# A change to a kernel

A Trainium2 kernel in raw Bass. Each change is traced through the code before it is run; then its result is given, and at the end why.

## The inputs

From the reference program:

~~~python
kernel_name = 'mk_seq_postln_d1_jaxref_r4_0025b4'
~~~

The reference program's inputs, by name, type and shape:

~~~text
L0_attn_tokens: float32 [8, 1024, 256]
L0_attn_qkv_w: float32 [768, 256]
L0_attn_qkv_b: float32 [768]
L0_attn_out_w: float32 [256, 256]
L0_attn_out_b: float32 [256]
L0_ffn_w_gate: float32 [704, 256]
L0_ffn_w_up: float32 [704, 256]
L0_ffn_w_down: float32 [256, 704]
~~~

## The kernel

This version passes the check below. Parts that the changes do not touch are left out, as marked.

~~~python
from contextlib import ExitStack
import concourse.bass as bass
from concourse import mybir
ALU = mybir.AluOpType
ACT = mybir.ActivationFunctionType
AX_X = mybir.AxisListType.X
F32 = mybir.dt.float32
F16 = mybir.dt.float16
BF16 = mybir.dt.bfloat16
F32R = mybir.dt.float32r
P = 128
FP4_BLOCK = 16
BELOW = 1.0 - 2.0 ** -24
STEP_SCALE = 2.0 ** 22
STEP_FLOOR = STEP_SCALE * (1.0 + 2.0 ** -7)
QK_SCALE = 1024.0
LN_EPS = 1e-5
def attention_and_fp4_ffn(nc, x, xT, qkv_wT, qkv_b, out_wT, out_b, gate_up_w, down_w,
                          rope_cos, rope_sin, identity, out):
    D, TOKENS = xT.shape
    HD = 16
    SEQ = rope_cos.shape[1] // HD * P
    H = D // HD
    I = down_w.shape[1]
    DC = D // P
    IC = -(-I // P)
    HALF = I // 2
    KB = SEQ // P
    TILES = TOKENS // P
    PAIRS = H // 2
    GH = 4
    NQ = 512
    QT = NQ // P
    QH = SEQ // NQ
    UNITS = TILES
    GROUPS = H // GH
    assert GROUPS * QH == KB and TOKENS // SEQ * KB == UNITS and KB // QH == QT == GROUPS
    QN = 4 * HD
    NB_I, NB_D = I // FP4_BLOCK, D // FP4_BLOCK
    GU_TILES = 2 * I // P
    W_TILES = GU_TILES + DC
    SM_SCALE = float(HD) ** -0.5 / QK_SCALE ** 2
    K_BASE = H * 4 * HD
    QK_SHIFT = K_BASE + HD
    ATTN = KB
    C0 = ATTN + QT
    C1, CQ, C2, C3, C4 = (C0 + k for k in (1, 2, 3, 4, 5))
    STEPS = UNITS + C4
    W_PLAN = {ATTN: [None, 0]} | {ATTN + k: [2 * k - 1, 2 * k] for k in range(1, W_TILES // 2 + 1)}
    W_LAST = max(W_PLAN)
    assert W_TILES % 2 == 1 and W_LAST < C2
    def item(u, lag, n=UNITS):
        return u - lag if 0 <= u - lag < n else None
    with ExitStack() as ctx:
        def sb(name, shape, dt=F32):
            return ctx.enter_context(nc.sbuf_tensor(name, shape, dt))
        def sem(name):
            return ctx.enter_context(nc.semaphore(name))
        ident = sb("ident", [P, P])
        wqkv_hi, wqkv_lo = sb("wqkv_hi", [P, DC, 3 * D], F32R), sb("wqkv_lo", [P, DC, 3 * D], F32R)
        wout = sb("wout", [P, DC, D])
        wgu_hi = sb("wgu_hi", [P, DC, 2 * I], F32R)
        wgu_lo = sb("wgu_lo", [P, DC, 2 * I], F32R)
        wdn_hi = sb("wdn_hi", [P, IC, D], F32R)
        wdn_lo = sb("wdn_lo", [P, IC, D], F32R)
        qkvb = sb("qkvb", [P, 3 * D])
        outb = sb("outb", [P, D])
# ... lines 68 to 84 left out
        VROW = H * (HD + 1) + HD - 1
        vbuf = sb("vbuf", [P, 2 * KB, VROW])
        prob = sb("prob", [P, 3, GH, NQ])
        osb = sb("osb", [P, NQ])
        sums = sb("sums", [P, 2, GH * NQ // P])
        xb = sb("xb", [P, D])
        oraw = sb("oraw", [P, DC, P])
        osum = sb("osum", [P, DC, P])
        onT = sb("onT", [P, DC, P])
        x1 = sb("x1", [P, 4, D])
        xqT_hi, xqT_lo = sb("xqT_hi", [P, DC, P], F32R), sb("xqT_lo", [P, DC, P], F32R)
        h = sb("h", [P, 2, IC * P])
        hqT_hi, hqT_lo = sb("hqT_hi", [P, IC, P], F32R), sb("hqT_lo", [P, IC, P], F32R)
        y2 = sb("y2", [P, 2, D])
        x_am, x_sc = sb("x_am", [P, NB_D]), sb("x_sc", [P, NB_D])
        x_v, x_e = sb("x_v", [P, D]), sb("x_e", [P, D], BF16)
        h_am, h_sc = sb("h_am", [P, NB_I]), sb("h_sc", [P, NB_I])
        h_v, h_e = sb("h_v", [P, I]), sb("h_e", [P, I], BF16)
        carrier = sb("carrier", [P, 1])
# ... lines 104 to 112 left out
        scores = ctx.enter_context(nc.psum_tensor("scores", [P, 2, 2, NQ], F32))
        pv = ctx.enter_context(nc.psum_tensor("pv", [P, NQ], F32))
        bank = [ctx.enter_context(nc.psum_tensor(f"bank{i}", [P, 512], F32)) for i in range(3)]
        BA, BB, BC = bank
        oS = nc.dram_tensor("attn_outT", [TOKENS // SEQ * H * 2 * HD, SEQ], F32).ap()
        rS = nc.dram_tensor("inverse_sums", [TOKENS // SEQ * H, SEQ], F32).ap()
        QUANT = ["reduce", "scale", "inverse", "v", "t", "r", "out"]
        ORDER = {
# ... lines 121 to 128 left out
            "act_exp": [f"e{j}{p}" for j in range(KB) for p in range(2)],
            "act_post": ["osb"],
            "act_xe": ["e"], "act_he": ["e"], "act_we": ["e"],
            "act_xqT": ["hi"], "act_gate": ["t0", "t1"], "act_hT": ["a", "b"],
            "vec_xs": ["lo"], "vec_qk": ["qk"], "vec_v": ["v"], "rot_s": ["rot_s"], "ssq": ["ssq"],
            "vec_norm": ["norm"],
            "vec_sums": ["recip"], "vec_c0": ["onT"],
            "vec_c1": ["y", "stats", "aggr"],
            "vec_xn": ["norm"], "vec_xq": QUANT, "vec_xqT": ["lo"],
            "vec_gate": ["s0", "h0", "s1", "h1"],
            "vec_hq": QUANT, "vec_hT": ["a", "b"],
            "vec_c4": ["y", "stats", "aggr", "out"],
            "vec_w": QUANT, "vec_wg": ["hi", "lo"], "vec_wd": ["hi_a", "hi_b", "a", "b"],
            "rot_c": ["rot_c"], "rot": ["rot"], "lo": ["lo_k", "lo_q"],
            "pool_rn": ["clamp", "rnorm"],
            "pool_xb": ["xb"],
            "pool_c1": ["veps", "rstd"], "pool_c4": ["veps", "rstd"],
        }
        S = {name: sem(name) for name in ORDER}
        def wait(eng, name, step, i):
            if 0 <= i:
                eng.wait_ge(S[name], len(ORDER[name]) * i + ORDER[name].index(step) + 1)
        d_wqkv = sem("d_wqkv")
        d_bias, d_table, d_late = sem("d_bias"), sem("d_table"), sem("d_late")
# ... lines 153 to 162 left out
        su_vec, su_act, su_pool = sem("su_vec"), sem("su_act"), sem("su_pool")
        N_LATE = 3
        N_SU_POOL = 3
        N_ORAW = 2 * DC
        def kT_landed(t):
            return d_kT[(t // KB) % 2][t % 2], 16 * (KB // 2 * (t // KB // 2) + t % KB // 2 + 1)
        def qT_landed(t):
            return d_qT[(t // QT) % 3][t % 2], 16 * (QT // 2 * (t // QT // 3) + t % QT // 2 + 1)
        def k_columns(t):
            first = (t // KB) % 2 * PAIRS
            return kT[:, first:first + PAIRS, t % KB * P:(t % KB + 1) * P]
        def q_columns(t):
            first = (t // QT) % 3 * PAIRS
            return qT[:, first:first + PAIRS, t % QT * P:(t % QT + 1) * P]
        def high_slots(t):
            return qk16[:, t % 2, :].rearrange("p (w n) -> p w n", w=2)[:, :, 0:K_BASE]\
                .rearrange("p w (h s d) -> p w h s d", s=4, d=HD)[:, :, :, 0:2, :]
        def sums_rows(dram, a, rows_a_head, row):
            head = (a // KB) * H + a % GROUPS * GH
            col = a // GROUPS % QH * NQ
            first = head * rows_a_head + row
            return dram[first:first + (GH - 1) * rows_a_head + 1:rows_a_head, col:col + NQ]\
                .rearrange("h (i n) -> h i n", n=GH * NQ // P)
        def low_parts(eng, t):
            for which, slots in ((1, slice(0, 4, 3)), (0, slice(2, 4))):
                heads = slice(which * H, (which + 1) * H)
                wait(eng, "act_qk", "hi", t)
                dst = qk16[:, t % 2, which * K_BASE:(which + 1) * K_BASE]\
                    .rearrange("p (h s d) -> p h s d", s=4, d=HD)[:, :, slots, :]
                eng.tensor_tensor(dst, qkn[:, heads, :][:, :, None, :].broadcast_to([P, H, 2, HD]),
                                  high_slots(t)[:, which, :, :, :], ALU.subtract).then_inc(S["lo"], 1)
        def rotate_cosine(eng, t):
            wait(eng, "vec_qk", "qk", t)
            wait(eng, "act_qk", "hi", t - 1)
            wait(eng, "lo", "lo_q", t - 1)
            table = cosb[:, t % KB:t % KB + 1, :].broadcast_to([P, 2 * H, HD])
            eng.tensor_tensor(rot_c[:].rearrange("p (h d) -> p h d", d=HD), qk[:].rearrange("p (h d) -> p h d", d=HD),
                              table, ALU.mult).then_inc(S["rot_c"], 1)
        def rotate(eng, t):
            wait(eng, "rot_c", "rot_c", t)
            wait(eng, "rot_s", "rot_s", t)
            eng.tensor_tensor(rot_c[:], rot_c[:], rot_s[:], ALU.add).then_inc(S["rot"], 1)
        def weight_shape(w):
            return (I, NB_I) if w < DC else (D, NB_D)
        def weights_of(u):
            return W_PLAN.get(u, [None, None])
        def first_half(flat):
            return flat[:].rearrange("p (c n) -> p c n", c=4)
        def second_half(flat):
            return flat[:, 0:(IC - 4) * P].rearrange("p (c n) -> p c n", c=IC - 4)
        def two_chunks(flat):
            return flat[:, 0:D].rearrange("p (c n) -> p c n", c=DC)
        block = ctx.enter_context(nc.Block())
        @block.sync
        def _(sp):
            def load_x(t):
                wait(sp, "vec_xs", "lo", t - 1)
                sp.dma_start(xT_s[:], xT[:, t * P:(t + 1) * P].rearrange("(c p) n -> p c n", p=P)).then_inc(d_xT, 16)
            def transpose(t):
                if not 0 <= t < TILES:
                    return
                flat = qk16[:, t % 2, 0:2 * K_BASE]
                wait(sp, "act_qk", "hi", t)
                wait(sp, "lo", "lo_k", t)
                if t % KB == 0:
                    wait(sp, "pe_sc", f"s{KB - 1}1", (t // KB - 1) * KB - 1)
                sp.dma_start_transpose(k_columns(t), flat[:, K_BASE:2 * K_BASE]).then_inc(kT_landed(t)[0], 16)
                wait(sp, "lo", "lo_q", t)
                if t % QT == 0:
                    wait(sp, "pe_sc", f"s{KB - 1}1", (t // QT - 2) * GROUPS - 1)
                sp.dma_start_transpose(q_columns(t), flat[:, 0:K_BASE]).then_inc(qT_landed(t)[0], 16)
            def load_weight(w):
                if w is None or w >= W_TILES:
                    return
                if w - 2 >= DC:
                    wait(sp, "pe_wg", "t", w - 2 - DC)
                else:
                    wait(sp, "pe_wd", "b", w - 2)
                rows = down_w[w * P:(w + 1) * P, :] if w < DC else gate_up_w[(w - DC) * P:(w - DC + 1) * P, :]
                sp.dma_start(h[:, w % 2, 0:weight_shape(w)[0]], rows).then_inc(d_w[w % 2], 16)
            load_x(0)
            sp.dma_start(wqkv_in[:, 0, :], qkv_wT[0:P, :]).then_inc(d_wqkv, 16)
            sp.dma_start(sinb[:], rope_sin.rearrange("p (t d) -> p t d", t=KB)).then_inc(d_table, 16)
            for dst, src in ((ident[:], identity), (wout[:], out_wT.rearrange("(c p) n -> p c n", p=P)),
                             (outb[:], out_b.partition_broadcast(P))):
                sp.dma_start(dst, src).then_inc(d_late, 16)
            load_weight(0)
            load_weight(1)
            for u in range(STEPS):
                a = item(u, ATTN + 1)
                if a is not None:
                    wait(sp, "act_post", "osb", a)
# ... lines 255 to 265 left out
                if a is not None:
                    wait(sp, "vec_sums", "recip", a)
                    sp.dma_start(sums_rows(rS, a, 1, 0), sums[:, a % 2, :]).then_inc(d_rsum[a % 2], 16)
                for t in (u - 2, u - 1):
                    if (u < ATTN and t == u - 2) or (u > ATTN and t == u - 1) or u == ATTN:
                        transpose(t)
                t = item(u, C0)
                if t is not None:
                    wait(sp, "vec_c0", "onT", t - 1)
                    if t % QT == 0:
                        for i in range(2):
                            sp.wait_ge(d_rsum[i], 16 * (QT // 2) * (t // QT + 1))
                    columns = slice(t % KB * P, (t % KB + 1) * P)
                    values = oS[:, columns].rearrange("(g h r) n -> g h r n", h=PAIRS, r=2 * HD)
                    for c in range(DC):
                        sp.dma_start(oraw[:, c, :], values[t // KB * DC + c, :, 0:HD, :]).then_inc(d_oraw, 16)
                        first = t // KB * H + c * PAIRS
                        inverse = rS[first:first + PAIRS, None, columns].broadcast_to([PAIRS, HD, P])
                        sp.dma_start(osum[:, c, :], inverse).then_inc(d_oraw, 16)
                t = item(u, C1 - 1)
                if t is not None:
# ... lines 287 to 289 left out
                if t is not None:
                    wait(sp, "vec_c4", "out", t)
                    sp.dma_start(out[t * P:(t + 1) * P, :], y2[:, t % 2, :]).then_inc(d_out[t % 2], 16)
            for i in range(2):
                sp.wait_ge(d_out[i], 16 * (TILES // 2))
# ... lines 295 to 297 left out
        def _(pe):
            pe.wait_ge(su_vec, 3)
            def score(a, j, parts=(0, 1)):
                k_pair = a // KB % 2 * PAIRS + a % GROUPS * 2
# ... lines 302 to 307 left out
                for p in parts:
                    wait(pe, "act_exp", f"e{(j - 1) % KB}{p}", a if j else a - 1)
                    for ab in range(2):
                        rows = slice(ab * QN, (ab + 1) * QN)
                        last = pe.matmul(scores[:, p, ab, :], kT[rows, k_pair + p, j * P:(j + 1) * P],
                                         qT[rows, q_pair + p, :], start=True, stop=True, tile_position=(ab * QN, 0))
                    last.then_inc(S["pe_sc"], 1)
            def output(a, j):
                if j == 0:
# ... lines 317 to 320 left out
                for hh in range(GH):
                    r = 2 * HD * hh
                    first = (a % GROUPS * GH + hh) * (HD + 1)
                    values = vbuf[:, a // KB % 2 * KB + j, first:first + 2 * HD]
                    last = pe.matmul(pv[r:r + 2 * HD, :], values, prob[:, (a * KB + j) % 3, hh, :],
                                     start=j == 0, stop=j == KB - 1, tile_position=(0, r))
                last.then_inc(S["pe_pv"], 1)
            def project_parts(out_, lhsT, rhs, cols, chunks, of):
                for c in chunks:
                    for l, w in ((0, 0), (1, 0), (0, 1)):
                        last = pe.matmul(out_, lhsT[l][:, c, :], rhs[w][:, c, cols], start=(c, l, w) == (0, 0, 0),
                                         stop=(c, l, w) == (of - 1, 0, 1))
                return last
            def transposes(out_, src, chunks):
                for k, c in enumerate(chunks):
                    last = pe.transpose(out_[:, k * P:(k + 1) * P], src[:, c * P:(c + 1) * P], ident[:])
                return last
            def gate(t, i):
                if t is None:
                    return
                if i == 0:
                    wait(pe, "vec_xqT", "lo", t)
                    if t == 0:
                        wait(pe, "vec_wg", "lo", GU_TILES - 1)
                        wait(pe, "vec_wd", "b", DC - 1)
                else:
                    wait(pe, "vec_gate", "s0", t)
                project_parts(BB[:, 0:HALF], (xqT_hi, xqT_lo), (wgu_hi, wgu_lo),
                              slice(i * HALF, (i + 1) * HALF), range(DC), DC).then_inc(S["pe_gate"], 1)
            def up(t, i):
                if t is None:
# ... lines 352 to 356 left out
                project_parts(BC[:, 0:HALF], (xqT_hi, xqT_lo), (wgu_hi, wgu_lo),
                              slice(I + i * HALF, I + (i + 1) * HALF), range(DC), DC).then_inc(S["pe_gate"], 1)
            def h_transposes(t, tb, part):
                if t is None:
                    return
                src = h[:, t % 2, :]
                if part == 0:
                    wait(pe, "vec_hq", "out", t)
                    wait(pe, "vec_v", "v", UNITS - 1 if tb is None else tb)
                    transposes(BA, src, range(4)).then_inc(S["pe_hT"], 1)
                else:
                    wait(pe, "vec_hT", "a", t)
                    transposes(BA, src, range(4, IC)).then_inc(S["pe_hT"], 1)
            def down(t, part):
                if t is None:
                    return
                if part == 0:
                    wait(pe, "vec_hT", "a", t)
                    wait(pe, "vec_gate", "h1", min(t + 1, TILES - 1))
                    if t == 0:
                        wait(pe, "vec_wd", "b", DC - 1)
                if part == 1:
                    wait(pe, "vec_hT", "b", t)
                last = project_parts(BC[:, 0:D], (hqT_hi, hqT_lo), (wdn_hi, wdn_lo), slice(0, D),
                                     ((0,), (1, 2, 3), (4, 5))[part], IC)
                if part == 2:
                    last.then_inc(S["pe_down"], 1)
            def attention_projection(t):
                if t is None:
                    return
                wait(pe, "vec_c0", "onT", t)
                wait(pe, "vec_gate", "s1", t - 2)
                if t == 0:
                    wait(pe, "vec_wd", "b", DC - 1)
                for c in range(DC):
                    last = pe.matmul(BB[:, 0:D], onT[:, c, :], wout[:, c, :], start=c == 0, stop=c == DC - 1)
                last.then_inc(S["pe_c1"], 1)
            def x_transposes(t):
                if t is None:
                    return
                wait(pe, "vec_xq", "out", t)
                wait(pe, "vec_c1", "y", min(t + 1, TILES - 1))
                transposes(BB, x_v, range(DC)).then_inc(S["pe_xT"], 1)
            def qk_projection(t, t3):
                if t is None:
                    return
                wait(pe, "vec_xs", "lo", t)
                wait(pe, "vec_v", "v", t - 1)
                if t3 is not None:
                    wait(pe, "vec_hT", "b", t3)
                project_parts(BA[:, 0:2 * D], (xT_hi, xT_lo), (wqkv_hi, wqkv_lo), slice(0, 2 * D), range(DC), DC)\
                    .then_inc(S["pe_qk"], 1)
            def v_projection(t):
                if t is None:
                    return
                wait(pe, "vec_qk", "qk", t)
                project_parts(BA[:, 0:D], (xT_hi, xT_lo), (wqkv_hi, wqkv_lo), slice(2 * D, 3 * D), range(DC), DC)\
                    .then_inc(S["pe_v"], 1)
            def weight_transposes(w):
                if w is None:
                    return
                wait(pe, "vec_w", "out", w)
                if w < DC:
                    wait(pe, "vec_wd", "b", w - 1)
                    transposes(BB, h[:, w % 2, :], range(4)).then_inc(S["pe_wd"], 1)
                    transposes(BC, h[:, w % 2, :], range(4, IC)).then_inc(S["pe_wd"], 1)
                else:
                    wait(pe, "vec_wd", "b", DC - 1)
                    wait(pe, "vec_wg", "lo", w - DC - 1)
                    transposes(BC, h[:, w % 2, :], range(DC)).then_inc(S["pe_wg"], 1)
            for u in range(STEPS):
                ta, tb, a, ap = item(u, 0), item(u, 1), item(u, ATTN), item(u, ATTN + 1)
                t1, tq, t2, t3 = item(u, C1), item(u, CQ), item(u, C2), item(u, C3)
                weights, earlier = weights_of(u), weights_of(u - 1)
                if u == ATTN:
                    pe.wait_ge(d_late, 16 * N_LATE)
                for m in range(KB // 2):
                    if a is not None and u < C2:
# ... lines 435 to 488 left out
        def _(act):
# ... lines 490 to 494 left out
            def exps(a, j):
                if a is None:
                    return
                wait(act, "pe_pv", f"o{(j - 3) % KB}", a if j >= 3 else a - 1)
                for p in range(2):
                    wait(act, "pe_sc", f"s{j}{p}", a)
                    act.activation(prob[:, (a * KB + j) % 3, 2 * p:2 * p + 2, :], scores[:, p, :, :], ACT.Exp,
                                   scale=SM_SCALE).then_inc(S["act_exp"], 1)
            def x_high(t):
                if t is None:
                    return
                act.wait_ge(d_xT, 16 * (t + 1))
                wait(act, "pe_v", "v", t - 1)
                act.activation(xT_hi[:], xT_s[:], ACT.Copy).then_inc(S["act_xs"], 1)
            def square(t):
                if t is None:
                    return
                wait(act, "vec_qk", "qk", t)
                wait(act, "rot", "rot", t - 1)
                act.activation(sq, qk[:].rearrange("p (h d) -> p h d", d=HD), ACT.Square)\
                   .then_inc(S["act_sq"], 1)
            def qk_high(t):
# ... lines 517 to 522 left out
                src = rot_c[:].rearrange("p (w h d) -> p w h d", w=2, d=HD)[:, :, :, None, :].broadcast_to([P, 2, H, 2, HD])
                act.activation(high_slots(t), src, ACT.Copy).then_inc(S["act_qk"], 1)
            def attention_sums(a):
                if a is None:
                    return
                wait(act, "pe_pv", f"o{KB - 1}", a)
                if a > 0:
                    act.wait_ge(d_osb, 16 * a)
                act.activation(osb[:], pv[:], ACT.Copy).then_inc(S["act_post"], 1)
# ... lines 532 to 538 left out
            def steps_of(t, v, e, quant, name):
                if t is None:
                    return
                wait(act, quant, "v", t)
                act.activation(e, v, ACT.Abs, scale=STEP_SCALE).then_inc(S[name], 1)
            def xq_high(t):
                if t is None:
                    return
                wait(act, "pe_xT", "xT", t)
                wait(act, "pe_gate", "u1", t - 1)
                act.activation(xqT_hi[:], two_chunks(BB), ACT.Copy).then_inc(S["act_xqT"], 1)
            def h_high(t, part):
                if t is None:
                    return
                if part == 0:
                    wait(act, "pe_hT", "a", t)
                    wait(act, "pe_down", "down", t - 1)
                    act.activation(hqT_hi[:, 0:4, :], first_half(BA), ACT.Copy).then_inc(S["act_hT"], 1)
                else:
                    wait(act, "pe_hT", "b", t)
                    act.activation(hqT_hi[:, 4:IC, :], second_half(BA), ACT.Copy).then_inc(S["act_hT"], 1)
            def weight_steps(w):
                if w is None:
                    return
                n = weight_shape(w)[0]
                steps_of(w, h_v[:, 0:n], h_e[:, 0:n], "vec_w", "act_we")
# ... lines 565 to 597 left out
        def _(dve):
            def quantize(src, dst, nb, floor, scratch, name, t, waits_e, waits_v, *part):
                am, sc, v, e = scratch
                n = nb * FP4_BLOCK
                blocks = lambda ap: ap.rearrange("p (b k) -> p b k", k=FP4_BLOCK)
                wide = lambda ap: ap[:, 0:nb, None].broadcast_to([P, nb, FP4_BLOCK])
                for k in part:
                    if k > 0:
                        wait(dve, name, QUANT[k - 1], t)
                    if k == 0:
                        op = dve.tensor_reduce(am[:, 0:nb], blocks(src), AX_X, ALU.max, apply_absolute_value=True)
                    elif k == 1:
                        op = dve.tensor_scalar(sc[:, 0:nb], am[:, 0:nb], 1.0 / 6.0, floor, ALU.mult, ALU.max)
                    elif k == 2:
                        op = dve.reciprocal(am[:, 0:nb], sc[:, 0:nb])
                    elif k == 3:
                        waits_v()
                        op = dve.scalar_tensor_tensor(blocks(v[:, 0:n]), blocks(src), BELOW, wide(am), ALU.mult,
                                                      ALU.mult)
                    elif k == 4:
                        waits_e()
                        op = dve.scalar_tensor_tensor(v[:, 0:n], e[:, 0:n], STEP_FLOOR, v[:, 0:n], ALU.max, ALU.add)
                    elif k == 5:
                        op = dve.scalar_tensor_tensor(v[:, 0:n], e[:, 0:n], STEP_FLOOR, v[:, 0:n], ALU.max,
                                                      ALU.subtract)
                    else:
                        op = dve.tensor_tensor(blocks(dst), blocks(v[:, 0:n]), wide(sc), ALU.mult)
                    op.then_inc(S[name], 1)
            for i in range(2):
                dve.memset(h[:, i, I:IC * P], 0.0).then_inc(su_vec, 1)
            dve.wait_ge(d_wqkv, 16 * DC)
            dve.wait_ge(su_act, 1)
            dve.tensor_tensor(wqkv_lo[:], wqkv_in, wqkv_hi[:], ALU.subtract).then_inc(su_vec, 1)
            dve.wait_ge(d_bias, 16)
            dve.wait_ge(d_table, 32)
            dve.wait_ge(su_vec, 3)
            dve.wait_ge(su_pool, N_SU_POOL)
            def split_x(t):
                if t is None:
                    return
                wait(dve, "act_xs", "hi", t)
                wait(dve, "pe_v", "v", t - 1)
                dve.tensor_tensor(xT_lo[:], xT_s[:], xT_hi[:], ALU.subtract).then_inc(S["vec_xs"], 1)
            def add_qk_bias(t):
                if t is None:
                    return
                wait(dve, "pe_qk", "qk", t)
                wait(dve, "rot_c", "rot_c", t - 1)
                wait(dve, "rot_s", "rot_s", t - 1)
                wait(dve, "act_sq", "square", t - 1)
                dve.tensor_tensor(qk[:], BA[:, 0:2 * D], qkvb[:, 0:2 * D], ALU.add).then_inc(S["vec_qk"], 1)
            def add_v_bias(t):
                if t is None:
# ... lines 651 to 658 left out
            def rotate_sine(t):
                if t is None:
                    return
                wait(dve, "vec_qk", "qk", t)
                wait(dve, "ssq", "ssq", t)
                swapped = qk[:].rearrange("p (h d e) -> p h d e", d=HD // 2, e=2)[:, :, :, ::-1]
                table = sinb[:, t % KB:t % KB + 1, :].rearrange("p o (d e) -> p o d e", e=2)\
                    .broadcast_to([P, 2 * H, HD // 2, 2])
                dve.tensor_tensor(rot_s[:].rearrange("p (h d e) -> p h d e", d=HD // 2, e=2), swapped,
                                  table, ALU.mult).then_inc(S["rot_s"], 1)
            def squared_norms(t):
                if t is None:
                    return
                wait(dve, "act_sq", "square", t)
                wait(dve, "pool_rn", "clamp", t - 1)
                dve.tensor_reduce(ssq[:], sq, AX_X, ALU.add).then_inc(S["ssq"], 1)
# ... lines 675 to 682 left out
            def invert_sums(a):
                if a is None:
                    return
                dve.wait_ge(d_sums[a % 2], 16 * (a // 2 + 1))
                dve.reciprocal(sums[:, a % 2, :], sums[:, a % 2, :]).then_inc(S["vec_sums"], 1)
            def divide(t):
                if t is None:
                    return
                dve.wait_ge(d_oraw, 16 * N_ORAW * (t + 1))
                wait(dve, "pe_c1", "attn_out", t - 1)
                dve.tensor_tensor(onT[:], oraw[:], osum[:], ALU.mult).then_inc(S["vec_c0"], 1)
            def attention_residual(t, *part):
                if t is None:
                    return
                row = x1[:, t % 4, :]
                if 0 in part:
                    wait(dve, "pe_c1", "attn_out", t)
                    wait(dve, "pool_xb", "xb", t)
                    wait(dve, "vec_c4", "y", t - 4)
                    dve.tensor_tensor(row, BB[:, 0:D], xb[:], ALU.add).then_inc(S["vec_c1"], 1)
                if 1 in part:
                    wait(dve, "vec_c1", "y", t)
                    dve.bn_stats(st1[:], row).then_inc(S["vec_c1"], 1)
                if 2 in part:
                    wait(dve, "vec_c1", "stats", t)
                    wait(dve, "vec_xn", "norm", t - 1)
                    dve.memset(carrier[:], 0.0)
                    dve.bn_aggr(mv1[:], st1[:]).then_inc(S["vec_c1"], 1)
            def first_norm(t):
                if t is None:
                    return
                row = x1[:, t % 4, :]
                wait(dve, "pool_c1", "rstd", t)
                dve.tensor_scalar(row, row, mv1[:, 0:1], rs1[:], ALU.subtract, ALU.mult).then_inc(S["vec_xn"], 1)
            def quantize_x1(t, *part):
                if t is None:
                    return
                if 0 in part:
                    wait(dve, "vec_xn", "norm", t)
                quantize(x1[:, t % 4, :], x_v[:], NB_D, 1e-12, (x_am, x_sc, x_v, x_e), "vec_xq", t,
                         lambda: wait(dve, "act_xe", "e", t), lambda: wait(dve, "pe_xT", "xT", t - 1), *part)
            def xqT_parts(t):
                if t is None:
                    return
                wait(dve, "act_xqT", "hi", t)
                wait(dve, "pe_gate", "u1", t - 1)
                dve.tensor_tensor(xqT_lo[:], two_chunks(BB), xqT_hi[:], ALU.subtract).then_inc(S["vec_xqT"], 1)
            def gated(t, i, part):
                if t is None:
                    return
                row = h[:, t % 2, i * HALF:(i + 1) * HALF]
                if part == 0:
                    wait(dve, "act_gate", f"t{i}", t)
                    dve.scalar_tensor_tensor(row, row, 1.0, BB[:, 0:HALF], ALU.add, ALU.mult)\
                       .then_inc(S["vec_gate"], 1)
                else:
                    wait(dve, "pe_gate", f"u{i}", t)
                    wait(dve, "vec_gate", f"s{i}", t)
                    dve.tensor_tensor(row, row, BC[:, 0:HALF], ALU.mult).then_inc(S["vec_gate"], 1)
            def quantize_h(t, *part):
                if t is None:
                    return
                row = h[:, t % 2, 0:I]
                if 0 in part:
                    wait(dve, "vec_gate", "h1", t)
                quantize(row, row, NB_I, 2e-12, (h_am, h_sc, h_v, h_e), "vec_hq", t,
                         lambda: wait(dve, "act_he", "e", t), lambda: None, *part)
            def hqT_parts(t, part):
                if t is None:
                    return
                if part == 0:
                    wait(dve, "act_hT", "a", t)
                    wait(dve, "pe_down", "down", t - 1)
                    dve.tensor_tensor(hqT_lo[:, 0:4, :], first_half(BA), hqT_hi[:, 0:4, :], ALU.subtract)\
                       .then_inc(S["vec_hT"], 1)
                else:
                    wait(dve, "act_hT", "b", t)
                    dve.tensor_tensor(hqT_lo[:, 4:IC, :], second_half(BA), hqT_hi[:, 4:IC, :], ALU.subtract)\
                       .then_inc(S["vec_hT"], 1)
            def ffn_residual(t, *part):
                if t is None:
                    return
                row = y2[:, t % 2, :]
                if 0 in part:
                    wait(dve, "pe_down", "down", t)
                    wait(dve, "vec_xn", "norm", t)
                    if t >= 2:
                        dve.wait_ge(d_out[t % 2], 16 * (t // 2))
                    dve.scalar_tensor_tensor(row, BC[:, 0:D], 0.5, x1[:, t % 4, :], ALU.mult, ALU.add)\
                       .then_inc(S["vec_c4"], 1)
                if 1 in part:
                    wait(dve, "vec_c4", "y", t)
                    dve.bn_stats(st2[:], row).then_inc(S["vec_c4"], 1)
                if 2 in part:
                    wait(dve, "vec_c4", "stats", t)
                    dve.memset(carrier[:], 0.0)
                    dve.bn_aggr(mv2[:], st2[:]).then_inc(S["vec_c4"], 1)
            def second_norm(t):
                if t is None:
                    return
                row = y2[:, t % 2, :]
                wait(dve, "pool_c4", "rstd", t)
                dve.tensor_scalar(row, row, mv2[:, 0:1], rs2[:], ALU.subtract, ALU.mult).then_inc(S["vec_c4"], 1)
            def weight_quantize(w, *part):
                if w is None:
                    return
                nb = weight_shape(w)[1]
                row = h[:, w % 2, 0:nb * FP4_BLOCK]
                if 0 in part:
                    dve.wait_ge(d_w[w % 2], 16 * (w // 2 + 1))
                    wait(dve, "vec_w", "out", w - 1)
                quantize(row, row, nb, 1e-12, (h_am, h_sc, h_v, h_e), "vec_w", w,
                         lambda: wait(dve, "act_we", "e", w), lambda: None, *part)
            def weight_parts(w):
                if w is None:
                    return
                if w < DC:
                    columns = slice(w * P, (w + 1) * P)
                    hi, lo = wdn_hi[:, :, columns], wdn_lo[:, :, columns]
                    wait(dve, "pe_wd", "a", w)
                    dve.tensor_copy(hi[:, 0:4, :], first_half(BB)).then_inc(S["vec_wd"], 1)
                    wait(dve, "pe_wd", "b", w)
                    dve.tensor_copy(hi[:, 4:IC, :], second_half(BC)).then_inc(S["vec_wd"], 1)
                    wait(dve, "vec_wd", "hi_a", w)
                    dve.tensor_tensor(lo[:, 0:4, :], first_half(BB), hi[:, 0:4, :], ALU.subtract)\
                       .then_inc(S["vec_wd"], 1)
                    wait(dve, "vec_wd", "hi_b", w)
                    dve.tensor_tensor(lo[:, 4:IC, :], second_half(BC), hi[:, 4:IC, :], ALU.subtract)\
                       .then_inc(S["vec_wd"], 1)
                else:
                    columns = slice((w - DC) * P, (w - DC + 1) * P)
                    wait(dve, "pe_wg", "t", w - DC)
                    dve.tensor_copy(wgu_hi[:, :, columns], two_chunks(BC)).then_inc(S["vec_wg"], 1)
                    wait(dve, "vec_wg", "hi", w - DC)
                    dve.tensor_tensor(wgu_lo[:, :, columns], two_chunks(BC), wgu_hi[:, :, columns], ALU.subtract)\
                       .then_inc(S["vec_wg"], 1)
            for u in range(STEPS):
                ta, tb = item(u, 0), item(u, 1)
# ... lines 821 to 828 left out
                    if tb is not None:
                        rotate_cosine(dve, tb)
                        rotate(dve, tb)
                    add_qk_bias(ta)
                    squared_norms(ta)
                    continue
                a, t0, t1, tq = item(u, ATTN + 1), item(u, C0), item(u, C1), item(u, CQ)
                t2, t3, t4 = item(u, C2), item(u, C3), item(u, C4)
                weights, earlier = weights_of(u), weights_of(u - 1)
                if u > ATTN:
                    squared_norms(tb)
                else:
                    normalise(before)
                    rotate_sine(tb)
                    low_parts(dve, before)
                    rotate_cosine(dve, tb)
                    rotate(dve, tb)
                first_norm(tq)
                if u > ATTN:
                    rotate_sine(tb)
                quantize_x1(tq, 0)
                add_v_bias(tb)
                weight_quantize(weights[0], *range(4))
                quantize_x1(tq, 1)
                ffn_residual(t4, 0)
                quantize_x1(tq, 2)
                ffn_residual(t4, 1)
                quantize_x1(tq, )
                ffn_residual(t4, 2)
                quantize_x1(tq, 3)
                gated(t2, 0, 0)
                hqT_parts(t3, 0)
                gated(t2, 0, 1)
                split_x(ta)
                quantize_x1(tq, 4, 5)
# ... lines 864 to 866 left out
                normalise(tb)
                if u == ATTN:
                    low_parts(dve, tb)
                gated(t2, 1, 0)
                gated(t2, 1, 1)
                invert_sums(a)
                weight_quantize(weights[1], *range(4))
                quantize_h(t2, 0, 1)
                quantize_x1(tq, 6)
                quantize_h(t2, 2)
                hqT_parts(t3, 1)
                quantize_h(t2, 3)
                attention_residual(t1, 0)
                add_qk_bias(ta)
                attention_residual(t1, 1)
                weight_quantize(weights[1], *range(4, 7))
                quantize_h(t2, 4)
# ... lines 884 to 893 left out
        def _(pool):
            pool.memset(vbuf[:], 1.0).then_inc(su_pool, 1)
            pool.memset(mhalf[:], -0.5).then_inc(su_pool, 1)
            pool.memset(epsb[:], LN_EPS).then_inc(su_pool, 1)
            pool.wait_ge(su_pool, N_SU_POOL)
            def inverse_norms(t):
                wait(pool, "ssq", "ssq", t)
                wait(pool, "pool_rn", "rnorm", t - 1)
                pool.tensor_scalar(ssqc[:], ssq[:], 1e-24, None, ALU.max).then_inc(S["pool_rn"], 1)
                wait(pool, "pool_rn", "clamp", t)
                wait(pool, "vec_norm", "norm", t - 2)
                pool.tensor_tensor(rnorm[:, t % 2, :], ssqc[:], mhalf[:].broadcast_to([P, 2 * H]), ALU.pow)\
                    .then_inc(S["pool_rn"], 1)
            def bias_x(t):
                if t is None:
                    return
                pool.wait_ge(d_x, 16 * (t + 1))
                pool.tensor_tensor(xb[:], xb[:], outb[:], ALU.add).then_inc(S["pool_xb"], 1)
            def inverse_deviation(t, after, name, read, mv, ve, rs, part):
                if t is None:
                    return
                if part == 0:
                    wait(pool, after, "aggr", t)
                    pool.tensor_tensor(ve[:], mv[:, 1:2], epsb[:], ALU.add).then_inc(S[name], 1)
                else:
                    wait(pool, name, "veps", t)
                    wait(pool, *read, t - 1)
                    pool.tensor_tensor(rs[:], ve[:], mhalf[:, 0:1], ALU.pow).then_inc(S[name], 1)
            for u in range(STEPS):
                ta, tb = item(u, 0), item(u, 1)
                tx, t1, t4 = item(u, C1 - 1), item(u, C1), item(u, C4)
                first = ("vec_c1", "pool_c1", ("vec_xn", "norm"), mv1, ve1, rs1)
                second = ("vec_c4", "pool_c4", ("vec_c4", "out"), mv2, ve2, rs2)
                if u == C1 - 1:
                    pool.wait_ge(d_late, 16 * N_LATE)
                if u < ATTN:
                    inverse_norms(ta)
                    continue
                if u > ATTN and tb is not None:
                    rotate_cosine(pool, tb)
                    inverse_norms(tb)
                    rotate(pool, tb)
                    low_parts(pool, tb)
                inverse_deviation(t4, *second, 0)
                inverse_deviation(t4, *second, 1)
                inverse_deviation(t1, *first, 0)
                inverse_deviation(t1, *first, 1)
                bias_x(tx)
def kernel(L0_attn_tokens, L0_attn_qkv_w, L0_attn_qkv_b, L0_attn_out_w, L0_attn_out_b,
           L0_ffn_w_gate, L0_ffn_w_up, L0_ffn_w_down):
    import numpy as np
    import concourse.bacc as bacc
    from concourse.bass_utils import run_bass_kernel_spmd
    B, SEQ, D = L0_attn_tokens.shape
    HD = 16
    inv_freq = (np.float32(1.0) / np.float32(2500) ** (np.arange(HD // 2, dtype=np.float32) / np.float32(HD // 2)))
    theta = (np.arange(SEQ, dtype=np.float32)[:, None] * inv_freq.astype(np.float32)[None, :]).astype(np.float32)
    cos = np.repeat(np.cos(theta.astype(np.float64)), 2, axis=1) * QK_SCALE
    sin = np.stack([-np.sin(theta.astype(np.float64)), np.sin(theta.astype(np.float64))], axis=-1).reshape(SEQ, HD)
    sin = sin * QK_SCALE
    def by_partition(table):
        return table.reshape(SEQ // P, P, HD).transpose(1, 0, 2).reshape(P, SEQ // P * HD)
    arrays = {
        "x": np.ascontiguousarray(L0_attn_tokens).reshape(B * SEQ, D),
        "xT": np.ascontiguousarray(np.asarray(L0_attn_tokens).reshape(B * SEQ, D).T),
        "qkv_wT": np.ascontiguousarray(np.asarray(L0_attn_qkv_w).T),
        "qkv_b": np.asarray(L0_attn_qkv_b),
        "out_wT": np.ascontiguousarray(np.asarray(L0_attn_out_w).T),
        "out_b": np.asarray(L0_attn_out_b),
        "gate_up_w": np.concatenate([np.asarray(L0_ffn_w_gate), np.asarray(L0_ffn_w_up)], axis=0),
        "down_w": np.ascontiguousarray(L0_ffn_w_down),
        "rope_cos": np.ascontiguousarray(by_partition(cos.astype(np.float32))),
        "rope_sin": np.ascontiguousarray(by_partition(sin.astype(np.float32))),
        "identity": np.eye(P, dtype=np.float32),
    }
    nc = bacc.Bacc("TRN2", target_bir_lowering=False, num_devices=1)
    args = [nc.dram_tensor(f"in_{n}", a.shape, mybir.dt.from_np(a.dtype), kind="ExternalInput").ap()
            for n, a in arrays.items()]
    res = nc.dram_tensor("out", (B * SEQ, D), F32, kind="ExternalOutput").ap()
    attention_and_fp4_ffn(nc, *args, res)
    got = run_bass_kernel_spmd(nc, [{f"in_{n}": a for n, a in arrays.items()}], core_ids=[0])
    return got.results[0]["out"].reshape(B, SEQ, D)
~~~

## The check

Each version is built for the chip and then run in the instruction-level simulator with its race detector on. The run must end, and the outputs must be finite and agree with the reference within bounds. A version can fail by a data race, a semaphore race, a deadlock, NaN or inf, wrong values, a read of memory that it has not written, or a refusal by the build. The simulator fills memory that was never written with NaN and refuses most reads of bytes that still belong to an earlier tile.

## Change 1, to the kernel above

~~~diff
--- before.py
+++ after.py
@@ -24,6 +24,8 @@
     I = down_w.shape[1]
     DC = D // P
     IC = -(-I // P)
+    HP = I - (IC - 1) * P
+    assert 2 * HP == P
     HALF = I // 2
     KB = SEQ // P
     TILES = TOKENS // P
@@ -58,7 +60,7 @@
             return ctx.enter_context(nc.semaphore(name))
         ident = sb("ident", [P, P])
         wqkv_hi, wqkv_lo = sb("wqkv_hi", [P, DC, 3 * D], F32R), sb("wqkv_lo", [P, DC, 3 * D], F32R)
-        wout = sb("wout", [P, DC, D])
+        wout_hi, wout_lo = sb("wout_hi", [P, DC, D], F32R), sb("wout_lo", [P, DC, D], F32R)
         wgu_hi = sb("wgu_hi", [P, DC, 2 * I], F32R)
         wgu_lo = sb("wgu_lo", [P, DC, 2 * I], F32R)
         wdn_hi = sb("wdn_hi", [P, IC, D], F32R)
@@ -90,11 +92,11 @@
         xb = sb("xb", [P, D])
         oraw = sb("oraw", [P, DC, P])
         osum = sb("osum", [P, DC, P])
-        onT = sb("onT", [P, DC, P])
+        onT_hi, onT_lo = sb("onT_hi", [P, DC, P], F32R), sb("onT_lo", [P, DC, P], F32R)
         x1 = sb("x1", [P, 4, D])
         xqT_hi, xqT_lo = sb("xqT_hi", [P, DC, P], F32R), sb("xqT_lo", [P, DC, P], F32R)
         h = sb("h", [P, 2, IC * P])
-        hqT_hi, hqT_lo = sb("hqT_hi", [P, IC, P], F32R), sb("hqT_lo", [P, IC, P], F32R)
+        hqT_hi, hqT_lo = sb("hqT_hi", [P, IC, P], F32R), sb("hqT_lo", [P, IC - 1, P], F32R)
         y2 = sb("y2", [P, 2, D])
         x_am, x_sc = sb("x_am", [P, NB_D]), sb("x_sc", [P, NB_D])
         x_v, x_e = sb("x_v", [P, D]), sb("x_e", [P, D], BF16)
@@ -132,13 +134,13 @@
             "act_xqT": ["hi"], "act_gate": ["t0", "t1"], "act_hT": ["a", "b"],
             "vec_xs": ["lo"], "vec_qk": ["qk"], "vec_v": ["v"], "rot_s": ["rot_s"], "ssq": ["ssq"],
             "vec_norm": ["norm"],
-            "vec_sums": ["recip"], "vec_c0": ["onT"],
+            "vec_sums": ["recip"], "vec_c0": ["onT", "lo"], "pool_c0": ["hi"], "vec_wo": ["hi", "lo"], "pool_hc": ["copy"], "vec_wc": ["copy"],
             "vec_c1": ["y", "stats", "aggr"],
             "vec_xn": ["norm"], "vec_xq": QUANT, "vec_xqT": ["lo"],
             "vec_gate": ["s0", "h0", "s1", "h1"],
-            "vec_hq": QUANT, "vec_hT": ["a", "b"],
+            "vec_hq": QUANT, "vec_hT": ["a", "c", "b"],
             "vec_c4": ["y", "stats", "aggr", "out"],
-            "vec_w": QUANT, "vec_wg": ["hi", "lo"], "vec_wd": ["hi_a", "hi_b", "a", "b"],
+            "vec_w": QUANT, "vec_wg": ["hi", "lo"], "vec_wd": ["hi_a", "hi_b", "a", "c", "b"],
             "rot_c": ["rot_c"], "rot": ["rot"], "lo": ["lo_k", "lo_q"],
             "pool_rn": ["clamp", "rnorm"],
             "pool_xb": ["xb"],
@@ -239,11 +241,13 @@
                 else:
                     wait(sp, "pe_wd", "b", w - 2)
                 rows = down_w[w * P:(w + 1) * P, :] if w < DC else gate_up_w[(w - DC) * P:(w - DC + 1) * P, :]
+                if w == 0:
+                    sp.wait_ge(su_vec, 2)
                 sp.dma_start(h[:, w % 2, 0:weight_shape(w)[0]], rows).then_inc(d_w[w % 2], 16)
             load_x(0)
             sp.dma_start(wqkv_in[:, 0, :], qkv_wT[0:P, :]).then_inc(d_wqkv, 16)
             sp.dma_start(sinb[:], rope_sin.rearrange("p (t d) -> p t d", t=KB)).then_inc(d_table, 16)
-            for dst, src in ((ident[:], identity), (wout[:], out_wT.rearrange("(c p) n -> p c n", p=P)),
+            for dst, src in ((ident[:], identity), (y2[:], out_wT.rearrange("(c p) n -> p c n", p=P)),
                              (outb[:], out_b.partition_broadcast(P))):
                 sp.dma_start(dst, src).then_inc(d_late, 16)
             load_weight(0)
@@ -271,7 +275,7 @@
                         transpose(t)
                 t = item(u, C0)
                 if t is not None:
-                    wait(sp, "vec_c0", "onT", t - 1)
+                    wait(sp, "vec_c0", "lo", t - 1)
                     if t % QT == 0:
                         for i in range(2):
                             sp.wait_ge(d_rsum[i], 16 * (QT // 2) * (t // QT + 1))
@@ -327,7 +331,7 @@
                 last.then_inc(S["pe_pv"], 1)
             def project_parts(out_, lhsT, rhs, cols, chunks, of):
                 for c in chunks:
-                    for l, w in ((0, 0), (1, 0), (0, 1)):
+                    for l, w in ((0, 0), (0, 1)) if c == IC - 1 else ((0, 0), (1, 0), (0, 1)):
                         last = pe.matmul(out_, lhsT[l][:, c, :], rhs[w][:, c, cols], start=(c, l, w) == (0, 0, 0),
                                          stop=(c, l, w) == (of - 1, 0, 1))
                 return last
@@ -365,6 +369,7 @@
                     wait(pe, "vec_v", "v", UNITS - 1 if tb is None else tb)
                     transposes(BA, src, range(4)).then_inc(S["pe_hT"], 1)
                 else:
+                    wait(pe, "pool_hc", "copy", t)
                     wait(pe, "vec_hT", "a", t)
                     transposes(BA, src, range(4, IC)).then_inc(S["pe_hT"], 1)
             def down(t, part):
@@ -384,13 +389,13 @@
             def attention_projection(t):
                 if t is None:
                     return
-                wait(pe, "vec_c0", "onT", t)
+                wait(pe, "vec_c0", "lo", t)
                 wait(pe, "vec_gate", "s1", t - 2)
                 if t == 0:
                     wait(pe, "vec_wd", "b", DC - 1)
-                for c in range(DC):
-                    last = pe.matmul(BB[:, 0:D], onT[:, c, :], wout[:, c, :], start=c == 0, stop=c == DC - 1)
-                last.then_inc(S["pe_c1"], 1)
+                    wait(pe, "vec_wo", "lo", 0)
+                project_parts(BB[:, 0:D], (onT_hi, onT_lo), (wout_hi, wout_lo), slice(0, D), range(DC), DC)\
+                    .then_inc(S["pe_c1"], 1)
             def x_transposes(t):
                 if t is None:
                     return
@@ -419,6 +424,7 @@
                 if w < DC:
                     wait(pe, "vec_wd", "b", w - 1)
                     transposes(BB, h[:, w % 2, :], range(4)).then_inc(S["pe_wd"], 1)
+                    wait(pe, "vec_wc", "copy", w)
                     transposes(BC, h[:, w % 2, :], range(4, IC)).then_inc(S["pe_wd"], 1)
                 else:
                     wait(pe, "vec_wd", "b", DC - 1)
@@ -623,8 +629,9 @@
                     else:
                         op = dve.tensor_tensor(blocks(dst), blocks(v[:, 0:n]), wide(sc), ALU.mult)
                     op.then_inc(S[name], 1)
-            for i in range(2):
-                dve.memset(h[:, i, I:IC * P], 0.0).then_inc(su_vec, 1)
+            dve.memset(h[HP:P, 0, 0:D], 0.0).then_inc(su_vec, 1)
+            dve.wait_ge(su_vec, 1)
+            dve.tensor_copy(wdn_lo[HP:P, IC - 1, :], h[HP:P, 0, 0:D]).then_inc(su_vec, 1)
             dve.wait_ge(d_wqkv, 16 * DC)
             dve.wait_ge(su_act, 1)
             dve.tensor_tensor(wqkv_lo[:], wqkv_in, wqkv_hi[:], ALU.subtract).then_inc(su_vec, 1)
@@ -689,8 +696,13 @@
                 if t is None:
                     return
                 dve.wait_ge(d_oraw, 16 * N_ORAW * (t + 1))
+                dve.tensor_tensor(oraw[:], oraw[:], osum[:], ALU.mult).then_inc(S["vec_c0"], 1)
+            def attention_low(t):
+                if t is None:
+                    return
+                wait(dve, "pool_c0", "hi", t)
                 wait(dve, "pe_c1", "attn_out", t - 1)
-                dve.tensor_tensor(onT[:], oraw[:], osum[:], ALU.mult).then_inc(S["vec_c0"], 1)
+                dve.tensor_tensor(onT_lo[:], oraw[:], onT_hi[:], ALU.subtract).then_inc(S["vec_c0"], 1)
             def attention_residual(t, *part):
                 if t is None:
                     return
@@ -757,7 +769,10 @@
                        .then_inc(S["vec_hT"], 1)
                 else:
                     wait(dve, "act_hT", "b", t)
-                    dve.tensor_tensor(hqT_lo[:, 4:IC, :], second_half(BA), hqT_hi[:, 4:IC, :], ALU.subtract)\
+                    rows = second_half(BA)
+                    dve.tensor_tensor(hqT_lo[:, 4, :], rows[:, 0, :], hqT_hi[:, 4, :], ALU.subtract)\
+                       .then_inc(S["vec_hT"], 1)
+                    dve.tensor_tensor(hqT_hi[HP:P, 5, :], rows[HP:P, 1, :], hqT_hi[HP:P, 5, :], ALU.subtract)\
                        .then_inc(S["vec_hT"], 1)
             def ffn_residual(t, *part):
                 if t is None:
@@ -793,6 +808,9 @@
                     wait(dve, "vec_w", "out", w - 1)
                 quantize(row, row, nb, 1e-12, (h_am, h_sc, h_v, h_e), "vec_w", w,
                          lambda: wait(dve, "act_we", "e", w), lambda: None, *part)
+                if len(QUANT) - 1 in part and w < DC:
+                    wait(dve, "vec_w", "out", w)
+                    dve.tensor_copy(h[:, w % 2, I:IC * P], h[:, w % 2, I - HP:I]).then_inc(S["vec_wc"], 1)
             def weight_parts(w):
                 if w is None:
                     return
@@ -807,7 +825,9 @@
                     dve.tensor_tensor(lo[:, 0:4, :], first_half(BB), hi[:, 0:4, :], ALU.subtract)\
                        .then_inc(S["vec_wd"], 1)
                     wait(dve, "vec_wd", "hi_b", w)
-                    dve.tensor_tensor(lo[:, 4:IC, :], second_half(BC), hi[:, 4:IC, :], ALU.subtract)\
+                    rows = second_half(BC)
+                    dve.tensor_tensor(lo[:, 4, :], rows[:, 0, :], hi[:, 4, :], ALU.subtract).then_inc(S["vec_wd"], 1)
+                    dve.tensor_tensor(lo[0:HP, 5, :], rows[0:HP, 1, :], hi[0:HP, 5, :], ALU.subtract)\
                        .then_inc(S["vec_wd"], 1)
                 else:
                     columns = slice((w - DC) * P, (w - DC + 1) * P)
@@ -832,6 +852,11 @@
                     add_qk_bias(ta)
                     squared_norms(ta)
                     continue
+                if u == ATTN:
+                    dve.wait_ge(d_late, 16 * N_LATE)
+                    dve.tensor_copy(wout_hi[:], y2[:]).then_inc(S["vec_wo"], 1)
+                    wait(dve, "vec_wo", "hi", 0)
+                    dve.tensor_tensor(wout_lo[:], y2[:], wout_hi[:], ALU.subtract).then_inc(S["vec_wo"], 1)
                 a, t0, t1, tq = item(u, ATTN + 1), item(u, C0), item(u, C1), item(u, CQ)
                 t2, t3, t4 = item(u, C2), item(u, C3), item(u, C4)
                 weights, earlier = weights_of(u), weights_of(u - 1)
@@ -844,6 +869,7 @@
                     rotate_cosine(dve, tb)
                     rotate(dve, tb)
                 first_norm(tq)
+                attention_low(t1)
                 if u > ATTN:
                     rotate_sine(tb)
                 quantize_x1(tq, 0)
@@ -853,7 +879,6 @@
                 ffn_residual(t4, 0)
                 quantize_x1(tq, 2)
                 ffn_residual(t4, 1)
-                quantize_x1(tq, )
                 ffn_residual(t4, 2)
                 quantize_x1(tq, 3)
                 gated(t2, 0, 0)
@@ -871,10 +896,9 @@
                 gated(t2, 1, 1)
                 invert_sums(a)
                 weight_quantize(weights[1], *range(4))
-                quantize_h(t2, 0, 1)
+                quantize_h(t2, 0, 1, 2)
+                hqT_parts(t3, 1)
                 quantize_x1(tq, 6)
-                quantize_h(t2, 2)
-                hqT_parts(t3, 1)
                 quantize_h(t2, 3)
                 attention_residual(t1, 0)
                 add_qk_bias(ta)
@@ -904,6 +928,17 @@
                 wait(pool, "vec_norm", "norm", t - 2)
                 pool.tensor_tensor(rnorm[:, t % 2, :], ssqc[:], mhalf[:].broadcast_to([P, 2 * H]), ALU.pow)\
                     .then_inc(S["pool_rn"], 1)
+            def attention_high(t):
+                if t is None:
+                    return
+                wait(pool, "vec_c0", "onT", t)
+                wait(pool, "pe_c1", "attn_out", t - 1)
+                pool.tensor_copy(onT_hi[:], oraw[:]).then_inc(S["pool_c0"], 1)
+            def repeat_columns(t):
+                if t is None:
+                    return
+                wait(pool, "vec_hq", "out", t)
+                pool.tensor_copy(h[:, t % 2, I:IC * P], h[:, t % 2, I - HP:I]).then_inc(S["pool_hc"], 1)
             def bias_x(t):
                 if t is None:
                     return
@@ -929,6 +964,7 @@
                 if u < ATTN:
                     inverse_norms(ta)
                     continue
+                repeat_columns(item(u, C3))
                 if u > ATTN and tb is not None:
                     rotate_cosine(pool, tb)
                     inverse_norms(tb)
@@ -939,6 +975,7 @@
                 inverse_deviation(t1, *first, 0)
                 inverse_deviation(t1, *first, 1)
                 bias_x(tx)
+                attention_high(item(u, C0))
 def kernel(L0_attn_tokens, L0_attn_qkv_w, L0_attn_qkv_b, L0_attn_out_w, L0_attn_out_b,
            L0_ffn_w_gate, L0_ffn_w_up, L0_ffn_w_down):
     import numpy as np
~~~

### Trace

1. The hunks in order.
 - HP and an assert on it.
 - `wout` becomes `wout_hi`/`wout_lo` (F32R), and `onT` becomes `onT_hi`/`onT_lo`. `hqT_lo` loses chunk 5.
 - ORDER: `vec_c0` gains "lo", `vec_hT` and `vec_wd` gain "c", and `pool_c0`, `vec_wo`, `pool_hc`, `vec_wc` are new.
 - SP: `load_weight(0)` waits `su_vec` 2, `out_wT` lands in `y2`, and the `oraw` refill waits "lo".
 - PE: two matmuls for chunk IC-1, new waits, and a split attention projection in BB.
 - DVE: setup memset plus copy, in-place `oraw`, `attention_low`, split low parts, a pad copy, the `wout` split at ATTN, an empty `quantize_x1` call removed, and `hqT_parts(t3, 1)` placed before `quantize_x1(tq, 6)`.
 - Pool: `attention_high` and `repeat_columns`.

2. Sizes. `BA[:, 0:2 * D]` in a 512-column bank, with DC chunks, fits D=256 and DC=2. `range(4, IC)` with part `(4, 5)` gives IC=6. `W_TILES % 2 == 1` makes GU_TILES = 2I/128 odd, so I=704, HALF=352, HP=704-640=64, and `2 * HP == P` holds. C1=C0+1, and C3=C2+1 by the tuple (1,2,3,4,5). SBUF growth is 2 KiB + 1 KiB - 0.5 KiB per partition; the total cannot be formed from the printed lines.

3. Does the algebra of chunk 5 hold? `h[:, .., 704:768]` receives columns 640:704, so after the transpose rows 0-63 and 64-127 carry the same values. ACT writes hi to both halves, then DVE writes `hqT_hi[64:128, 5]` = value - hi = lo. The weight chunk is repeated likewise, so `wdn_hi[:, 5]` = [whi; whi], while `wdn_lo[:, 5]` = [wlo; 0]. Products (0,0) and (0,1) give hi·whi + lo·whi + hi·wlo + lo·0, which is the old three products. The stop tuple (5, 0, 1) is still reached, and start stays at (0, 0, 0). For D-sized projections c is 0 or 1 and never 5, so the three products remain.

4. Who writes `wdn_lo[64:128, 5]`? The DVE memset of `h[64:128, 0, 0:256]` raises `su_vec` to 1, DVE waits for 1, and the copy raises it to 2. `wqkv_lo` makes 3, the same total that PE and DVE wait for. `lo[0:HP, 5, :]` leaves the zero half alone. `load_weight(0)` overwrites that part of `h` only after `sp.wait_ge(su_vec, 2)`. The memset and copy wait on nothing from SP, so no cycle arises. All increments come from one FIFO engine. Starts at partition 64 match on input and output.

5. Can a transpose read an unwritten pad, now that the memset of pad columns is gone? For weights 0 and 1, the DVE copy follows `wait(dve, "vec_w", "out", w)`, and PE waits `vec_wc` before chunks 4-5. The plan is [None, 0] then [1, 2]; `weights[1]` at ATTN runs `range(4, 7)`, which includes part 6. The call finishing `weights[0]` is in left-out lines, but `vec_w` "out" for w=1 must come from a call with part 6 in it. Weights 2 to 12 transpose only columns 0:256. For activations, Pool copies after `vec_hq` "out", and PE waits `pool_hc` before part 1. Both pads are written first.

6. Can a pad be overwritten early? `repeat_columns(t+2)` needs `vec_hq` "out" t+2, hence `pe_gate` of t+2. PE issues that gate at step t+2+C2, after `h_transposes(t)` at t+C3. The Trainium skill's tensor-engine page says MATMULs start and complete in program order, so the transpose read is over. ACT's later write to that `h` slot has the same chain, and PE had waited for Pool's read through `pool_hc`. `load_weight(2)` waits `pe_wd` "b" of 0, which follows `vec_wc`.

7. Counts of split steps. `vec_hT` increments a, c, b in that program order, so "a" is 3t+1 and "b" is 3t+3. `vec_wd` goes hi_a, hi_b, a, c, b, so "b" is 5w+5. PE `down` part 1 waits "b" before chunks 4-5 in part 2, after the in-place write to `hqT_hi`. ACT rewrites `hqT_hi` for t+1 after `pe_down` t. BA is reused by `qk_projection` after "b", so the second read is covered. The in-place subtraction has one PSUM and one SBUF input, both at partition 64.

8. `vec_c0` order: is onT(0), lo(0), onT(1), lo(1) really produced? `attention_low(t1)` is printed right after `first_norm`. `divide(t0)` is not printed. SP waits `vec_sums` "recip" for a before the `oraw` DMA, so `divide` must come after `invert_sums(a)`, in the left-out tail, or the passing version would hang. At C0 DVE makes onT(0); at C1 lo(0) and then onT(1). The counts are 1, 2, 3, so "lo" of t-1 is 2t.

9. Data around `oraw`. DVE multiplies in place, Pool reads after "onT", and DVE reads after `pool_c0`. SP refills after "lo" t-1, which follows both reads. `onT_hi` is rewritten after `pe_c1` t-1, and PE had waited "lo" t-1, which followed DVE's read of it. `onT_lo` also waits `pe_c1` t-1. Pool touches only SBUF here, so its lack of PSUM access does not matter.

10. Is there a cycle through Pool? At step u, `attention_high(t0)` waits on `divide` of step u, and on PE's projection of t0-1=t1, also step u. DVE's "lo" for t1 needs Pool's step u-1. `repeat_columns(t3)` needs "out" from DVE step u-1: `hqT_parts(t3, 0)`, printed before the left-out mid-step lines, needs transposes that need "out", and `quantize_h(t2, 4)` is late in the step, so "out" falls in the tail. Pool step u thus depends on DVE step u-1, and DVE's tail of u-1 needs nothing from Pool step u. SP's wait for "lo" at u is met early in DVE's step, before the `recip` it already awaited. No cycle forms.

11. The reorder on DVE: `hqT_parts(t3, 1)` needs `pe_hT` "b", which needs `pool_hc`, given at Pool's step start. `x_transposes` waits for `vec_c1` "y", which DVE issued after `hqT_parts` before too, so PE's part 1 already precedes it. The removed empty call issued nothing.

12. `y2` as staging: [P, 2, 256] matches the source. DVE waits `d_late` 48 and copies to `wout_hi`; `wout_lo` waits "hi". PE waits `vec_wo` "lo". The first `ffn_residual` write to `y2` is after `pe_c1`, hence after both reads. That use closes.

13. Precision: the projection now omits only lo·lo, like the qkv projection. The Pool copy to F32R is a new rounding place; the low part is computed from what was stored, so a different rounding is absorbed.

14. No fault was found. The riskiest access is PE's read of the pad columns that were once memset, closed by `wait(pe, "pool_hc", "copy", t)`. What remains open is the space total and the left-out lines. The forecast is a pass.

Verdict before the run: it passes the check (chance of passing: 85 in 100).

### Result

The version passed the check.

## Why change 1 passed

A near version deadlocked:

~~~text
DeadlockException: Deadlock detected!
simulate(): machine quiescent with 16 timeline(s) still parked — deadlock:
  Core 0: PE is stuck at I-1867 (Matmult, kernel.py:340): vec_wc (Sem133) is 0 and must be >= 1. Nothing found on this core adds to it.
  Core 0: ACT is stuck at I-13271 (Activation, kernel.py:537): pe_pv (Sem103) is 7 and must be >= 8. PE I-1877 (Matmult, kernel.py:329) would add 1, but comes 8 instructions after I-1867, where PE is stuck; 504 more instructions would add to it.
[cut]
~~~

From that version to this one:

~~~diff
--- before.py
+++ after.py
@@ -809,5 +809,5 @@
                 quantize(row, row, nb, 1e-12, (h_am, h_sc, h_v, h_e), "vec_w", w,
                          lambda: wait(dve, "act_we", "e", w), lambda: None, *part)
-                if 7 in part and w < DC:
+                if len(QUANT) - 1 in part and w < DC:
                     wait(dve, "vec_w", "out", w)
                     dve.tensor_copy(h[:, w % 2, I:IC * P], h[:, w % 2, I - HP:I]).then_inc(S["vec_wc"], 1)
~~~

The easiest place to break is the new wait `wait(pe, "vec_wc", "copy", w)`, which PE meets before it transposes chunks 4-5 of a down weight. The semaphore has one source, the pad copy at the end of `weight_quantize`, and a condition on `part` guards it. `QUANT` has 7 names, indices 0 to 6, so `len(QUANT) - 1` is 6. The call `weight_quantize(weights[1], *range(4, 7))` passes 4, 5, 6. At step ATTN, `weights[1]` is 0, so the copy for weight 0 runs and raises `vec_wc` to the 1 that PE needs.

The near version tested `7 in part`. The printed calls pass only 0 to 6, and `QUANT` has no index 7. The copy was never emitted. The message says so: `vec_wc` "is 0 and must be >= 1", and "Nothing found on this core adds to it". PE I-1867 stops there. ACT I-13271 then waits for `pe_pv`, whose next increment comes from PE I-1877, 8 instructions behind.

The rule comes from the code and the message: a wait needs an increment that is actually emitted. The parent kernel had no such wait; its setup memset cleared the pad columns. The simulator pass is no chip run; a run on a chip is not run.

The trace in hindsight. The forecast was right. Step 5 decided it: it matched `weights[1]` with `range(4, 7)`, "which includes part 6", so the copy that raises `vec_wc` is emitted. It did not compute `len(QUANT) - 1` in words, but 6 is that value. Steps 5, 8 and 10 leaned on left-out lines: the call finishing `weights[0]`, the place of `divide`, and the tail of the DVE loop. The result settles those for this simulator, with the space total that step 2 left open and the precision of step 13.

To carry over. When a change adds a wait on a semaphore whose only increment sits under a build-time condition, evaluate that condition with the real list length and the arguments of each call, and confirm that the increment is emitted for every item waited on.
